# A change to a kernel

A Trainium2 kernel in raw Bass. Each change is traced through the code before it is run; then its result is given, and at the end why.

## The inputs

The reference program's inputs, by name, type and shape:

~~~text
x: float32 [2, 512, 512]
ctx_512: float32 [2, 1024, 128]
g_xattn: float32 [1]
g_ffn: float32 [1]
L0_xattn_Wq: float32 [2048, 512]
L0_xattn_w_kc_q: float32 [16, 128, 384]
L0_xattn_w_kc_kv: float32 [16, 128, 128]
L0_xattn_W_qr: float32 [16, 384, 64]
L0_xattn_W_kr: float32 [16, 128, 64]
L0_xattn_Wo: float32 [512, 2048]
L0_ffn_w1: float32 [2048, 512]
L0_ffn_g1: float32 [512]
L0_ffn_w2: float32 [2048, 512]
L0_ffn_g2: float32 [512]
L0_ffn_w3: float32 [512, 2048]
L0_ffn_g3: float32 [2048]
~~~

## The kernel

This version passes the check below. Parts that the changes do not touch are left out, as marked.

~~~python
from contextlib import ExitStack
import numpy as np
import concourse.bass as bass
from concourse import mybir
ALU = mybir.AluOpType
ACT = mybir.ActivationFunctionType
F32 = mybir.dt.float32
F32R = mybir.dt.float32r
BF16 = mybir.dt.bfloat16
FP8 = mybir.dt.float8e4
I32 = mybir.dt.int32
I16 = mybir.dt.int16
AX_X = mybir.AxisListType.X
P = 128
BATCH, SEQ, DIM = 2, 512, 512
LCTX, DC = 1024, 128
HEADS, HK, DCQ, R = 16, 128, 384, 64
FF = 2048
TOK = BATCH * SEQ
TT = TOK // P
ST = SEQ // P
LT = LCTX // P
DT = DIM // P
QT = DCQ // P
PAIRS = HEADS // 2
UNITS = 2 * HEADS
NF = 512
WPARTS = 4
WHALF = FF // 2
LN_EPS = 1e-05
RMS_EPS = 1e-08
# ... lines 32 to 45 left out
SUM_HALVES, QUANT_HALVES, SUM_PAIRS = 6, 8, 4
# ... lines 47 to 55 left out
        before = task[:2] == ("out", 3)
# ... lines 57 to 80 left out
BANKS = 3
# ... lines 82 to 93 left out
PLACE = {v: {u: PLACE0[v] + i for i, u in enumerate(us)} for v, us in USERS.items()}
# ... lines 95 to 97 left out
def bank_before(variant, user):
    at = PLACE[variant][user] - BANKS
# ... lines 100 to 108 left out
def build(nc, A):
    with ExitStack() as ctx:
        def sb(name, shape, dt=F32):
            return ctx.enter_context(nc.sbuf_tensor(name, shape, dt))
        def pst(name, shape, dt=F32):
            return ctx.enter_context(nc.psum_tensor(name, shape, dt))
        def sem(name):
            return ctx.enter_context(nc.semaphore(name))
        ident = sb("ident", [P, P])
        x_sb = sb("x_sb", [P, TT, DIM])
        small = sb("small", [P, 256])
        wq8 = sb("wq8", [P, 3 * WPARTS, FF], FP8)
        E = sb("E", [P, 2, ST, LCTX])
# ... lines 122 to 135 left out
        minus_half = small[:, 176:184]
# ... lines 137 to 139 left out
        ln2_rstd = small[:, 208:216]
        ln2_nbias = small[:, 216:224]
        ln2_eps = small[:, 224:232]
        ln_nbias = small[:, 248:256]
        ln2_mv = small[:, 232:248].rearrange("p (t c) -> p t c", c=2)
        att = ExitStack()
        def sa(name, shape, dt=F32):
            return att.enter_context(nc.sbuf_tensor(name, shape, dt))
# ... lines 148 to 178 stand in the diff
        qn12 = sb("qn12", [P, 2, 2, DIM], I16)
        q12T = sb("q12T", [P, 2, 2, DT, P], BF16)
# ... lines 181 to 190 stand in the diff
        y_rms = fs[:, 8:16]
        y_am = fs[:, 28:32]
        y_fac = fs[:, 32:36]
        y_deq = fs[:, 36:40]
        h_ms = fs[:, 40:42]
        h_rms = fs[:, 42:44]
        h_am4 = fs[:, 44:52]
# ... lines 198 to 200 left out
        g3 = E[:, 0, 0:2, :].rearrange("p a b -> p (a b)")
        ps_s = pst("ps_s", [P, 2, LCTX])
        ps_ctx = pst("ps_ctx", [P, NF])
        ps_b = pst("ps_b", [P, 3, NF])
        ps_et, ps_side = ps_b[:, 0:2, :], ps_b[:, 2, :]
        ps_s4 = ps_s[:, :, :].rearrange("p a (b c) -> p (a b) c", c=NF)
        halves = E[:, :, :, :].rearrange("p h a b -> p h (a b)")
        xn = halves[:, :, 2 * LCTX:].rearrange("p h (t d) -> p h t d", d=DIM)
        kv_raw = halves[:, :, 0:LCTX].rearrange("p h (l d) -> p h l d", d=DC)
        rot = halves[:, :, LCTX:2 * LCTX].rearrange("p h (l d) -> p h l d", d=DC)
# ... lines 211 to 217 stand in the diff
        kv_ready = [sem("kv0_ready"), sem("kv1_ready")]
        ln_var, ln_bias, rope_pool, kvlo_ready = (sem(n) for n in ("ln_var", "ln_bias", "rope_pool", "kvlo_ready"))
        kvhi_ready, kvt_psum, kvthi_ready, kvt_ready = (
            sem(n) for n in ("kvhi_ready", "kvt_psum", "kvthi_ready", "kvt_ready"))
        gate_ready, mz_zeroed = sem("gate_ready"), sem("mz_zeroed")
        side_done, side_hi, side_freed = sem("side_done"), sem("side_hi"), sem("side_freed")
        wkhi_ready, wk_ready = sem("wkhi_ready"), sem("wk_ready")
        scores_done, max_done, exp_done, inv_done, scaled = (
            sem(n) for n in ("scores_done", "max_done", "exp_done", "inv_done", "scaled"))
        et_done, ethi_done, et_split, pv_done, ctxhi_done, ctx_done = (
            sem(n) for n in ("et_done", "ethi_done", "et_split", "pv_done", "ctxhi_done", "ctx_done"))
        pool_passed, pe_passed, dve_passed, act_passed = (sem(n) for n in ("pool_passed", "pe_passed", "dve_passed", "act_passed"))
        w_taken, w_total, mean_chain, w_tanh_ready, w_tern_ready = (
            sem(n) for n in ("w_taken", "w_total", "mean_chain", "w_tanh_ready", "w_tern_ready"))
# ... lines 232 to 252 left out
        def next_unit(p, w):
            return unit_ahead(p, w, 1)
        y_ready, yg_ready, yam_ready, yms_ready, yrms_ready, yfac_chain, q12_ready, ydeq_ready = (
            sem(n) for n in ("y_ready", "yg_ready", "yam_ready", "yms_ready", "yrms_ready",
                             "yfac_chain", "q12_ready", "ydeq_ready"))
        t12_done, q12T_ready, gate_done, up_done, sil_done, h_done, hg_done, ham_ready = (
            sem(n) for n in ("t12_done", "q12T_ready", "gate_done", "up_done", "sil_done", "h_done", "hg_done",
                             "ham_ready"))
        hms_ready, hms_scaled, hrms_ready, hfac_chain, q3_ready, t3_done, et_free = (
            sem(n) for n in ("hms_ready", "hms_scaled", "hrms_ready", "hfac_chain", "q3_ready",
                             "t3_done", "et_free"))
        hdeq_ready = sem("hdeq_ready")
        mm3_done, side_read, stored, ffn_chain, atanh_dve, atanh_act, ln2_var, ln2_done, ln2_bias = (
            sem(n) for n in ("mm3_done", "side_read", "stored", "ffn_chain", "atanh_dve", "atanh_act", "ln2_var",
                             "ln2_done", "ln2_bias"))
# ... lines 268 to 279 stand in the diff
                    step(2 * j + k, k, mm=True, norm=True, turn=True, quant=True, out=True)
            step(6, 0, mm=True, turn=True, quant=True, out=True)
# ... lines 282 to 375 stand in the diff
                            pe.wait_ge(q3_ready, t - 1)
                        pe.wait_ge(et_free, 2 * t + (a - 5 + ET_FREE0))
                        for b in range(8):
                            last = nc.tensor.transpose(t3[:, a, b, :], qn3[:, k, (8 * a + b) * P:(8 * a + b + 1) * P].bitcast(BF16), identb[:, :])
                        last.then_inc(t3_done, 1)
                if out:
                    pe.wait_ge(et_free, 2 * t + (ET_FREE0 - 2))
                    pe.wait_ge(side_read, t + (SIDE_READ0 - 2))
                    pe.sem_inc(pe_passed, 1)
                    for f in range(FF // P):
                        last = nc.tensor.matmul(ps_side, q3T[:, k, f, :], wq8[:, 2 * DT + f // 4, (f % 4) * NF:(f % 4 + 1) * NF],
                                                start=(f == 0), stop=(f == FF // P - 1))
                    last.then_inc(mm3_done, 1)
            ffn_steps(step, pe.Fori)
        def atanh_act_part(act, i):
            if i == 0:
                act.wait_ge(atanh_dve, 4)
                nc.scalar.activation(f_scr[:, 3:6], f_scr[:, 0:3], ACT.Ln).then_inc(atanh_act, 1)
            else:
                act.wait_ge(atanh_dve, 5)
                nc.scalar.activation(f_scr[:, 6:9], f_atanh, ACT.Tanh).then_inc(atanh_act, 1)
        def norm_act(act, t, k):
            if isinstance(t, int) and t in (-2, 0):
                act.wait_ge(ln2_bias, 1 if t < 0 else 2)
            if not (isinstance(t, int) and t < 0):
# ... lines 401 to 415 stand in the diff
                if norm:
# ... lines 417 to 430 stand in the diff
                        copy_act(q3T[:, k, 8 * a:8 * a + 8, :].rearrange("p c s -> p (c s)"), t3[:, a, :]).then_inc(et_free, 1)
                if quant:
                    if not (isinstance(t, int) and t < 3):
                        act.wait_ge(t3_done, 2 * t - 4)
# ... lines 435 to 446 stand in the diff
            chain_count[0] += 1
            ins.then_inc(ffn_chain, 1)
            dve.wait_ge(ffn_chain, chain_count[0])
        def ln2_stats(dve, i):
            tiles = range(TT)[LN2_GROUPS[i]]
            if i < 2:
                dve.wait_ge(side_freed, side_index(7, "last", ("out", i, 1)) + 1)
            else:
                dve.wait_ge(side_read, SIDE_READ0)
            for t in tiles:
                last = nc.vector.bn_stats(ln_st[:, t, :], x_sb[:, t, :])
            link(dve, last)
            for t in tiles:
                last = nc.vector.bn_aggr(ln2_mv[:, t, :], ln_st[:, t, :])
            link(dve, last)
            cols = LN2_GROUPS[i]
            nc.vector.tensor_scalar(ln2_eps[:, cols], ln2_mv[:, cols, 1], LN_EPS, None, ALU.add).then_inc(ln2_var, 1)
        def ln2_negbias(dve, i):
            cols = LN2_GROUPS[i]
            dve.wait_ge(ln2_done, i + 1)
            nc.vector.scalar_tensor_tensor(ln2_nbias[:, cols], ln2_mv[:, cols, 0], -1.0, ln2_rstd[:, cols], ALU.mult, ALU.mult)\
                .then_inc(ln2_bias, 1)
            link(dve, nc.vector.tensor_tensor(y_ms[:, cols], ln2_rstd[:, cols], ln2_rstd[:, cols], ALU.mult))
            link(dve, nc.vector.tensor_tensor(y_ms[:, cols], y_ms[:, cols], ln2_mv[:, cols, 1], ALU.mult))
            nc.vector.tensor_scalar(y_ms[:, cols], y_ms[:, cols], RMS_EPS, None, ALU.add).then_inc(yms_ready, 1)
        def atanh_part(dve, i):
            one_m, arg = f_scr[:, 9:12], f_scr[:, 0:3]
            if i == 0:
                nc.vector.tensor_scalar(one_m, w_mean, -1.0, 1.0, ALU.mult, ALU.add).then_inc(atanh_dve, 1)
                dve.wait_ge(atanh_dve, 1)
                nc.vector.reciprocal(f_scr[:, 12:15], one_m).then_inc(atanh_dve, 1)
                dve.wait_ge(atanh_dve, 2)
                nc.vector.tensor_scalar(f_scr[:, 15:18], w_mean, 1.0, None, ALU.add).then_inc(atanh_dve, 1)
                dve.wait_ge(atanh_dve, 3)
                nc.vector.tensor_tensor(arg, f_scr[:, 15:18], f_scr[:, 12:15], ALU.mult).then_inc(atanh_dve, 1)
            elif i == 1:
                dve.wait_ge(atanh_act, 1)
                nc.vector.tensor_scalar(f_atanh, f_scr[:, 3:6], 0.5, None, ALU.mult).then_inc(atanh_dve, 1)
                link(dve, nc.vector.tensor_tensor(f_scr[:, 15:18], f_scr[:, 15:18], one_m, ALU.mult))
                link(dve, nc.vector.reciprocal(f_scr[:, 12:15], f_scr[:, 15:18]))
            else:
                dve.wait_ge(atanh_act, 2)
                link(dve, nc.vector.tensor_tensor(f_scr[:, 6:9], w_mean, f_scr[:, 6:9], ALU.subtract))
                link(dve, nc.vector.tensor_tensor(f_scr[:, 6:9], f_scr[:, 6:9], f_scr[:, 12:15], ALU.mult))
                link(dve, nc.vector.tensor_tensor(f_atanh, f_atanh, f_scr[:, 6:9], ALU.add))
                link(dve, nc.vector.tensor_scalar(f_atanh, f_atanh, 1.0 / QMAX, None, ALU.mult))
                link(dve, nc.vector.tensor_scalar(f_w127, f_atanh, g_tanh[:, 1:2], None, ALU.mult))
# ... lines 494 to 501 left out
        def norm_max(dve, t, k):
            dve.wait_ge(yg_ready, 2 * t + 6)
            nc.vector.tensor_reduce(y_am[:, 2 * k:2 * k + 2], yg[:, k, :, :], AX_X, ALU.max,
                                    apply_absolute_value=True).then_inc(yam_ready, 1)
        def norm_quant(dve, t, k):
            dve.wait_ge(yrms_ready, (1 if t < 0 else 2) if isinstance(t, int) and t < 2 else 3)
            dve.wait_ge(yam_ready, t + 3)
            scales(dve, y_am[:, 2 * k:2 * k + 2], fs[:, bass.ds(t + 10, 1)], y_fac[:, 2 * k:2 * k + 2], yfac_chain, 3 * t + 6)
            if not (isinstance(t, int) and t < 0):
                dve.wait_ge(t12_done, t + 1)
            for i in range(2):
                last = nc.vector.tensor_scalar(qn12[:, k, i, :], yg[:, k, i, :], y_fac[:, 2 * k + i:2 * k + i + 1], QMAX,
                                               ALU.mult, ALU.min)
            last.then_inc(q12_ready, 1)
        def norm_deq(dve, t, k):
            if not (isinstance(t, int) and t < 0):
                dve.wait_ge(h_done, 4 * t + 4)
            nc.vector.tensor_tensor(y_deq[:, 2 * k:2 * k + 2], y_am[:, 2 * k:2 * k + 2], f_atanh[:, 0:2], ALU.mult)\
                .then_inc(ydeq_ready, 1)
        def dve_last_outs(dve):
            for s in range(2):
                dve.wait_ge(side_done, LAST_SIDE + s + 1)
                x = x_sb[:, 6 + s, :]
# ... lines 525 to 581 stand in the diff
                    nc.vector.tensor_reduce(h_am[:, n:n + 1], h_am4[:, 4 * n:4 * n + 4], AX_X, ALU.max).then_inc(hfac_chain, 1)
                    dve.wait_ge(hfac_chain, HCH * t - (HCH - 1))
                    scales(dve, h_am[:, n:n + 1], h_rms[:, n:n + 1], h_fac[:, n:n + 1], hfac_chain, HCH * t - (HCH - 1))
# ... lines 585 to 616 stand in the diff
        def load_qw(sp, p):
            sp.dma_start(wkcq_s[:, :, :, :], A["wkcqT"][bass.ds(p, 1)].rearrange("o q h t k -> q (o h) t k")).then_inc(ld_qw, 16)
            sp.dma_start(wqr_s[:, :, :, :], A["wqr"][bass.ds(p, 1)].rearrange("o q h t r -> q (o h) t r")).then_inc(ld_qw, 16)
            sp.dma_start(wq_s[:, :, :], A["wq"][bass.ds(p, 1)].rearrange("o h k d -> k (o h) d")).then_inc(ld_qw, 16)
        def load_kr(sp, p):
            sp.dma_start(wkr_s[:, :, :], A["wkr"][bass.ds(p, 1)].rearrange("o h d r -> d (o h) r")).then_inc(ld_kr, 16)
        def sp_pair(sp, p, variant, mode):
            if variant != "last":
                sp.wait_ge(side_done, 2 if is0(p) else SIDE_PER_PAIR * p + (SIDE_BASE - SIDE_PER_PAIR + ORDER["mid"][("a",)] + 1))
                load_qw(sp, p + 1)
                sp.wait_ge(wk_ready, p + 1)
                load_kr(sp, p + 1)
            if not is0(p):
                sp.wait_ge(side_done, SIDE_PER_PAIR * p + (SIDE_BASE - SIDE_PER_PAIR + ORDER["mid"][("b", 1)] + 1))
            sp.dma_start(wkv_s[:, :, :], A["wkv"][bass.ds(p, 1)].rearrange("o h k d -> k (o h) d")).then_inc(ld_bw, 16)
            sp.dma_start(wo_s[:, :, :], A["woT"][bass.ds(p, 1)].rearrange("o h k d -> k (o h) d")).then_inc(ld_bw, 16)
# ... lines 633 to 642 left out
        def _(sp):
            for b in range(BATCH):
                for t in (ST * b, ST * b + 2):
                    sp.dma_start(x_sb[:, t:t + 2, :], x_dram[:, t:t + 2, :]).then_inc(ld_x[b], 16)
                sp.dma_start(kv_raw[:, b, :, :], ctx_dram[:, b, :, :]).then_inc(ld_ctx[b], 16)
                if b == 0:
                    sp.dma_start(trig, trig_dram).then_inc(ld_ctx[0], 16)
            sp.wait_ge(kv_ready[0], 1)
            sp.wait_ge(kv_ready[1], 1)
            sp_pair(sp, 0, "first", "sum")
            with sp.Fori(1, 4) as p:
                sp_pair(sp, p, "mid", "sum")
            with sp.Fori(4, 7) as p:
# ... lines 656 to 671 stand in the diff
            pool.dma_start(g_raw[:, 1:2], A["g_f"].partition_broadcast(P)).then_inc(ld_gate, 16)
            for b in range(BATCH):
                cols = slice(ST * b, ST * b + ST)
                pool.wait_ge(ln_var, b + 1)
                nc.gpsimd.tensor_tensor(ln_rstd[:, cols], ln_eps[:, cols], minus_half[:, cols], ALU.pow).then_inc(pow_done, 1)
                if b == 0:
                    pool.wait_ge(ld_ctx[0], 32)
                    pool.wait_ge(ld_ctx[1], 16)
                    turn_a, turn_b, scale, add = rope_parts(nc.gpsimd, 1)
# ... lines 681 to 683 left out
                    scale().then_inc(rope_pool, 1)
                    pool.wait_ge(rope_pool, 2)
                    add().then_inc(kv_ready[1], 1)
# ... lines 687 to 692 left out
        def out_matmuls(into, u, s):
            for h in range(2):
                cols = slice((2 * s + h) * P, (2 * s + h + 1) * P)
# ... lines 696 to 699 left out
        def side_matmuls(pe, p, variant, task, into, at=None):
# ... lines 701 to 717 left out
            elif kind == "k":
# ... lines 719 to 722 left out
                cols = slice(j * NF, (j + 1) * NF)
# ... lines 724 to 749 left out
        def score_matmuls(pe, p, w, s):
# ... lines 751 to 754 left out
            for j in range(2):
                cols = slice(j * NF, (j + 1) * NF)
# ... lines 757 to 789 left out
        def pe_pair(pe, p, variant, mean=False):
            for w in range(4):
                tasks = side_tasks(w, variant == "first", variant == "last")
                for c in range(LT):
# ... lines 794 to 805 left out
                    last.then_inc(et_done, 1)
                    ahead, half = SCORE_STEP.get(c, (4, 0))
                    if w + ahead < (4 if variant == "last" else 6) and ahead < 4:
                        if (w + ahead, half) == (2, 0) and not is0(p):
                            pe.wait_ge(side_freed, side_index(p, "mid", max(BATCH1, key=ORDER["mid"].get)) + (1 - SIDE_PER_PAIR))
                        elif (w + ahead, half) == (4, 0):
                            pe.wait_ge(side_freed, side_index(p, variant, max(BATCH0, key=ORDER[variant].get)) + 1)
                        score_matmuls(pe, *unit_ahead(p, w, ahead), half)
                    for back, tile in PV_STEP[c]:
                        if not (variant == "first" and w < back):
                            pv_matmuls(pe, *((p, w - back) if w >= back else (p - 1, 3)), tile)
# ... lines 817 to 822 stand in the diff
                pe.wait_ge(ctx_done, UNITS)
                pe.wait_ge(side_freed, LAST_SIDE)
            out_matmuls(ps_b[:, s % 3, :], 3, s).then_inc(side_done, 1)
        @block.tensor
        def _(pe):
            def task(i):
                side_matmuls(pe, 0, "first", PROLOGUE_TASKS[i], ps_b[:, PRO_BANK[i], :], at=i)
# ... lines 830 to 878 left out
        def copy_act(out, in_):
            return nc.scalar.activation(out, in_, ACT.Copy)
        def side_high(act, p, variant, task, bank_in, at=None):
# ... lines 882 to 884 left out
            if kind == "k":
                _, b, j = task
                cols = slice(j * NF, (j + 1) * NF)
# ... lines 888 to 896 left out
        def exp_tile(act, p, w, t):
            act.wait_ge(max_done, 16 * p + (4 * w + t + 1))
            k = (w % 2) * ST + t
            nc.scalar.activation(E[:, w % 2, t, :], ps_s[:, t % 2, :], ACT.Exp, bias=negmax[:, k:k + 1],
                                 accum_out=rowsum[:, k:k + 1]).then_inc(exp_done, 1)
# ... lines 902 to 904 left out
        def sum_half(act, p, g):
# ... lines 906 to 909 left out
            at = p * 2 + (8 * j + half)
# ... lines 911 to 946 left out
        def _(act):
# ... lines 948 to 972 left out
            for t in range(ST):
# ... lines 974 to 976 left out
                if t in (1, 2):
                    act.wait_ge(ln_bias, 1)
                    for u in (ST, ST + 1) if t == 1 else (ST + 2, ST + 3):
                        nc.scalar.activation(xn[:, 1, u - ST, :], x_sb[:, u, :], ACT.Identity, bias=ln_nbias[:, u:u + 1],
                                             scale=ln_rstd[:, u:u + 1]).then_inc(xn_ready, 1)
# ... lines 982 to 984 left out
            for t, bank_in in zip(range(ST, TT), (ps_ctx[:, :], ps_s4[:, 0, :], ps_s4[:, 1, :], ps_ctx[:, :])):
# ... lines 986 to 989 left out
            kv_high(1)
            act_pair(act, 0, "first", "sum")
            with act.Fori(1, 4) as p:
                act_pair(act, p, "mid", "sum")
# ... lines 994 to 999 stand in the diff
            return nc.vector.tensor_tensor(out, full, hi.bitcast(F32), ALU.subtract)
        def side_low(dve, p, variant, task, bank_in, at=None, hi_at=None):
            kind = task[0]
            if kind in HI_KINDS:
                dve.wait_ge(side_hi, (hi_index(p, variant, task) if at is None else hi_at) + 1)
            else:
                dve.wait_ge(side_done, (side_index(p, variant, task) if at is None else at) + 1)
            if kind == "m":
                nc.vector.tensor_copy(mz[:, 0, 0:R], bank_in[:, 0:R])
                last = nc.vector.tensor_copy(mz[:, 1, R:P], bank_in[:, P:P + R])
            elif kind == "a":
                last = nc.vector.tensor_copy(a_sb[:, :, :].rearrange("p c r -> p (c r)"), bank_in)
            elif kind == "k":
                _, b, j = task
                cols = slice(j * NF, (j + 1) * NF)
# ... lines 1015 to 1038 left out
        def round_half(dve, p, g):
# ... lines 1040 to 1047 left out
            at = p * (WPARTS * FF // 4) + (j * FF // 4 + half * WHALF // 4 - SUM_PAIRS * WPARTS * FF // 4)
# ... lines 1049 to 1079 left out
        def _(dve):
# ... lines 1081 to 1087 left out
            def stats(b):
                cols = slice(ST * b, ST * b + ST)
# ... lines 1090 to 1099 left out
            def kvt_low(g):
                b, hf = divmod(g, 2)
                cols = slice(hf * NF, (hf + 1) * NF)
# ... lines 1103 to 1113 left out
            turn_a, turn_b, scale, add = rope_parts(nc.vector, 0)
# ... lines 1115 to 1196 left out
~~~

## The check

Each version is built for the chip and then run in the instruction-level simulator with its race detector on. The run must end, and the outputs must be finite and agree with the reference within bounds. A version can fail by a data race, a semaphore race, a deadlock, NaN or inf, wrong values, a read of memory that it has not written, or a refusal by the build. The simulator fills memory that was never written with NaN and refuses most reads of bytes that still belong to an earlier tile. The race detector takes semaphore waits and drains, with what follows from them, as order. Queue order serves between TensorE's matmuls and transposes, except in the row-tile case below; on another engine it does not order a compute instruction's write after an earlier compute instruction's read, whatever the distance. It also counts as data races, when nothing orders them, two engines on one PSUM bank and 32-partition quadrant, reads included; two matmuls from different row tiles of one tiling mode into one bank and quadrant; and two Pool instructions in which different Q7 cores both read or both write the same 16 partitions, the cores being counted from each operand's start partition. A wait on an engine's compute instruction covers its earlier compute instructions. Most reads of SBUF or PSUM bytes last written under another tensor's name are refused, padding included.

## Change 1, to the kernel above

~~~diff
--- before.py
+++ after.py
@@ -148,31 +148,31 @@
         xnT = sa("xnT", [P, DT, TOK])
         kvT_hi = sa("kvT_hi", [P, BATCH, LCTX], F32R)
         kvT_lo = sa("kvT_lo", [P, BATCH, LCTX], F32R)
+        k_hi = sa("k_hi", [P, BATCH, LCTX], F32R)
+        k_lo = sa("k_lo", [P, BATCH, LCTX], F32R)
+        q_hi = sa("q_hi", [P, BATCH, SEQ], F32R)
+        q_lo = sa("q_lo", [P, BATCH, SEQ], F32R)
+        wq_s = sa("wq_s", [P, 2, DIM])
+        wkcq_s = sa("wkcq_s", [P, 2, QT, HK])
+        wqr_s = sa("wqr_s", [P, 2, QT, R])
+        w_stage = sa("w_stage", [P, 2, WHALF])
+        w_neg = sa("w_neg", [P, WHALF], BF16)
+        w_tern = sa("w_tern", [P, WHALF], FP8)
+        a_sb = sa("a_sb", [P, DT, P])
+        mz = sa("mz", [P, 2, P])
+        wk_hi = sa("wk_hi", [P, 2, R], F32R)
+        wk_lo = sa("wk_lo", [P, 2, R], F32R)
+        wkr_s = sa("wkr_s", [P, 2, R])
         kv_hi = sa("kv_hi", [P, BATCH, LT, DC], F32R)
         kv_lo = sa("kv_lo", [P, BATCH, LT, DC], F32R)
         et_hi = sa("et_hi", [P, ET_RING, NF], F32R)
         et_lo = sa("et_lo", [P, ET_RING, NF], F32R)
-        k_hi = sa("k_hi", [P, BATCH, LCTX], F32R)
-        k_lo = sa("k_lo", [P, BATCH, LCTX], F32R)
-        q_hi = sa("q_hi", [P, BATCH, SEQ], F32R)
-        q_lo = sa("q_lo", [P, BATCH, SEQ], F32R)
         ctx_hi = sa("ctx_hi", [P, 2, SEQ], F32R)
         ctx_lo = sa("ctx_lo", [P, 2, SEQ], F32R)
-        a_sb = sa("a_sb", [P, DT, P])
-        mz = sa("mz", [P, 2, P])
         b_hi = sa("b_hi", [P, 2, DIM], F32R)
         b_lo = sa("b_lo", [P, 2, DIM], F32R)
-        wk_hi = sa("wk_hi", [P, 2, R], F32R)
-        wk_lo = sa("wk_lo", [P, 2, R], F32R)
-        wq_s = sa("wq_s", [P, 2, DIM])
-        wkcq_s = sa("wkcq_s", [P, 2, QT, HK])
-        wqr_s = sa("wqr_s", [P, 2, QT, R])
         wkv_s = sa("wkv_s", [P, 2, DC])
-        wkr_s = sa("wkr_s", [P, 2, R])
         wo_s = sa("wo_s", [P, 2, DIM])
-        w_stage = sa("w_stage", [P, 2, WHALF])
-        w_neg = sa("w_neg", [P, WHALF], BF16)
-        w_tern = sa("w_tern", [P, WHALF], FP8)
         att.close()
         fs = sb("fs", [P, 64])
         identb = sb("identb", [P, P], BF16)
@@ -181,10 +181,10 @@
         y_f = sb("y_f", [P, 2, DIM])
         yg = sb("yg", [P, 2, 2, DIM])
         g12 = sb("g12", [P, 2, DIM])
-        junk_h = sb("junk_h", [P, FF])
         sil = sb("sil", [P, 2, NF])
         h_f = sb("h_f", [P, 2, FF])
         hg = sb("hg", [P, 2, FF])
+        junk_h = sb("junk_h", [P, FF])
         qn3 = sb("qn3", [P, 2, FF], I16)
         q3T = sb("q3T", [P, 2, FF // P, P], BF16)
         y_ms = fs[:, 0:8]
@@ -211,7 +211,7 @@
         trig = w_stage[:, 0, 0:LT * DC].rearrange("p (c l d) -> p c l d", c=2, d=DC // 2)
         ld_x, ld_ctx = ([sem(n + str(b)) for b in range(BATCH)] for n in ("ld_x", "ld_ctx"))
         ld_const, ld_gate = sem("ld_const"), sem("ld_gate")
-        ld_qw, ld_kr, ld_bw, ld_g = (sem(n) for n in ("ld_qw", "ld_kr", "ld_bw", "ld_g"))
+        ld_qw, ld_kr, ld_bw, ld_g, ld_g3 = (sem(n) for n in ("ld_qw", "ld_kr", "ld_bw", "ld_g", "ld_g3"))
         ld_w = [sem("ld_w0"), sem("ld_w1")]
         dve_pro, pow_done, xn_ready, xnt_psum, xnt_copied = (
             sem(n) for n in ("dve_pro", "pow_done", "xn_ready", "xnt_psum", "xnt_copied"))
@@ -268,12 +268,8 @@
         HC = FF // NF
         HCH = 4
         T3_AT = (1, 2)
-        def turn_at(t):
-            return 3 if isinstance(t, int) and t == 0 else 0
         SIDE_READ0, ET_FREE0 = 1, 2
         def ffn_steps(step, loop):
-            step(-1, 1, turn=True)
-            step(0, 0, mm=True, norm=True, turn=True)
             step(1, 1, mm=True, norm=True, turn=True, quant=True)
             with loop(1, 3) as j:
                 for k in (0, 1):
@@ -282,94 +278,132 @@
             step(7, 1, mm=True, quant=True, out=True)
             step(8, 0, quant=True, out=True)
             step(9, 1, out=True)
+        STATS_AT = {(1, 7): 0, (2, 7): 1}
+        NEGBIAS_AT = {(2, 1): 0, (3, 2): 1}
+        NORM_AT = {(2, 2): (-2, 0), (2, 3): (-1, 1), (3, 4): (0, 0)}
+        ROWMAX_AT = {(2, 5): (-2, 0), (3, 1): (-1, 1)}
+        ROWQUANT_AT = {(2, 6): (-2, 0), (3, 2): (-1, 1)}
+        ATANH_DVE_AT = {(2, 1): 0, (2, 7): 1, (3, 0): 2}
+        ATANH_ACT_AT = {(2, 6): 0, (2, 7): 1}
+        ROWDEQ_AT = {(3, 0): (-2, 0), (3, 2): (-1, 1)}
+        TURN_AT = {(3, 0): (-1, 1), (3, 3): (0, 0)}
+        TURNED_AT = {(3, 1): (-1, 1), (3, 4): (0, 0)}
+        GATE_UP_AT = {(3, 2): 0, (3, 4): 1, (3, 5): 2, (3, 7): 3}
+        SILU_AT = {(3, 3): 0, (3, 5): 1, (3, 6): 2}
+        PRODUCT_AT = {(3, 3): 0, (3, 5): 1, (3, 6): 2}
+        HMAX_AT = {(3, 5): 0, (3, 7): 1}
         LN2_GROUPS = (slice(0, 2), slice(2, ST), slice(ST, TT))
         def t12_bank(t):
-            return (ps_s4[:, 3, :] if isinstance(t, int) and t < 0 else ps_ctx[:, :]).bitcast(BF16)
+            return (ps_s4[:, 3, :] if isinstance(t, int) and t < 1 else ps_ctx[:, :]).bitcast(BF16)
         def x_tile(t):
             return x_sb[:, bass.ds(t, 1), :].rearrange("p o d -> p (o d)")
         def ffn_sp(sp):
-            sp.wait_ge(et_done, LT * (UNITS - 2) + 1)
+            sp.wait_ge(et_done, LT * (UNITS - 3) + 1)
             sp.dma_start(g12[:, 0, :], A["g1"].partition_broadcast(P)).then_inc(ld_g, 16)
             sp.dma_start(g12[:, 1, :], A["g2"].partition_broadcast(P)).then_inc(ld_g, 16)
             sp.wait_ge(et_done, LT * (UNITS - 1))
-            sp.dma_start(g3, A["g3"].partition_broadcast(P)).then_inc(ld_g, 16)
+            sp.dma_start(g3, A["g3"].partition_broadcast(P)).then_inc(ld_g3, 16)
             with sp.Fori(0, TT) as t:
                 sp.wait_ge(side_read, t + (SIDE_READ0 + 1))
                 sp.dma_start(out_dram[:, bass.ds(t, 1), :], x_sb[:, bass.ds(t, 1), :]).then_inc(stored, 16)
             sp.wait_ge(stored, 16 * TT)
+        def ln2_root(pool, i):
+            cols = LN2_GROUPS[i]
+            pool.wait_ge(ln2_var, i + 1)
+            nc.gpsimd.tensor_tensor(ln2_rstd[:, cols], ln2_eps[:, cols], minus_half[:, cols], ALU.pow).then_inc(ln2_done, 1)
+        def rms_root(pool, i):
+            cols = LN2_GROUPS[i]
+            pool.wait_ge(yms_ready, i + 1)
+            nc.gpsimd.tensor_tensor(y_rms[:, cols], y_ms[:, cols], minus_half[:, cols], ALU.pow).then_inc(yrms_ready, 1)
+        def normed(pool, t, k):
+            if not (isinstance(t, int) and t < 0):
+                pool.wait_ge(q12_ready, t + 1)
+            pool.wait_ge(y_ready, t + 3)
+            for i in range(2):
+                nc.gpsimd.tensor_tensor(yg[:, k, i, :], y_f[:, k, :], g12[:, i, :], ALU.mult).then_inc(yg_ready, 1)
+        def gain(pool, t, k, c):
+            cols = slice(c * NF, (c + 1) * NF)
+            if c == 0 and not (isinstance(t, int) and t < 2):
+                pool.wait_ge(q3_ready, t - 1)
+            pool.wait_ge(h_done, 4 * t + (c + 1))
+            nc.gpsimd.tensor_tensor(hg[:, k, cols], h_f[:, k, cols], g3[:, cols], ALU.mult).then_inc(hg_done, 1)
+        def hidden_root(pool, t, k):
+            ms = h_ms[:, k:k + 1]
+            pool.wait_ge(hms_ready, t + 1)
+            pool.sem_inc(pool_passed, 1)
+            nc.gpsimd.tensor_scalar(ms, ms, 1.0 / FF, RMS_EPS, ALU.mult, ALU.add).then_inc(hms_scaled, 1)
+            pool.wait_ge(hms_scaled, t + 1)
+            nc.gpsimd.tensor_tensor(h_rms[:, k:k + 1], ms, minus_half[:, 0:1], ALU.pow).then_inc(hrms_ready, 1)
+        def ffn_pool_early(pool, t):
+            if t == 1:
+                rms_root(pool, 0)
+                pool.wait_ge(ld_g, 32)
+                normed(pool, -2, 0)
+            elif t == 3:
+                normed(pool, -1, 1)
+                ln2_root(pool, 1)
+                rms_root(pool, 1)
         def ffn_pool(pool):
-            def ln2_root(i):
-                cols = LN2_GROUPS[i]
-                pool.wait_ge(ln2_var, i + 1)
-                nc.gpsimd.tensor_tensor(ln2_rstd[:, cols], ln2_eps[:, cols], minus_half[:, cols], ALU.pow).then_inc(ln2_done, 1)
-            def rms_root(i):
-                cols = LN2_GROUPS[i]
-                pool.wait_ge(yms_ready, i + 1)
-                nc.gpsimd.tensor_tensor(y_rms[:, cols], y_ms[:, cols], minus_half[:, cols], ALU.pow).then_inc(yrms_ready, 1)
-            def inv_root(ms, scaled_sem, ready_sem, n, out, t):
-                pool.sem_inc(pool_passed, 1)
-                nc.gpsimd.tensor_scalar(ms, ms, 1.0 / n, RMS_EPS, ALU.mult, ALU.add).then_inc(scaled_sem, 1)
-                pool.wait_ge(scaled_sem, t + 1)
-                nc.gpsimd.tensor_tensor(out, ms, minus_half[:, 0:1], ALU.pow).then_inc(ready_sem, 1)
-            def normed(t, k):
-                if not (isinstance(t, int) and t < 0):
-                    pool.wait_ge(q12_ready, t + 1)
-                pool.wait_ge(y_ready, t + 3)
-                for i in range(2):
-                    nc.gpsimd.tensor_tensor(yg[:, k, i, :], y_f[:, k, :], g12[:, i, :], ALU.mult).then_inc(yg_ready, 1)
             def step(t, k, mm=False, norm=False, turn=False, quant=False, out=False):
                 if norm:
-                    normed(t, k)
+                    normed(pool, t, k)
                 for c in range(HC if mm else 0):
-                    if mm:
-                        cols = slice(c * NF, (c + 1) * NF)
-                        if c == 0 and not (isinstance(t, int) and t < 2):
-                            pool.wait_ge(q3_ready, t - 1)
-                        pool.wait_ge(h_done, 4 * t + (c + 1))
-                        nc.gpsimd.tensor_tensor(hg[:, k, cols], h_f[:, k, cols], g3[:, cols], ALU.mult).then_inc(hg_done, 1)
+                    gain(pool, t, k, c)
+                    if c == 1 and isinstance(t, int) and t == 1:
+                        ln2_root(pool, 2)
                 if mm:
-                    pool.wait_ge(hms_ready, t + 1)
-                    inv_root(h_ms[:, k:k + 1], hms_scaled, hrms_ready, FF, h_rms[:, k:k + 1], t)
-                if isinstance(t, int) and t == 0:
-                    ln2_root(2)
+                    hidden_root(pool, t, k)
                 if isinstance(t, int) and t == 1:
-                    rms_root(2)
-            ln2_root(0)
-            rms_root(0)
-            ln2_root(1)
-            rms_root(1)
-            pool.wait_ge(ld_g, 48)
-            normed(-2, 0)
-            normed(-1, 1)
+                    rms_root(pool, 2)
+            pool.wait_ge(ld_g3, 16)
+            gain(pool, 0, 0, 0)
+            gain(pool, 0, 0, 1)
+            normed(pool, 0, 0)
+            gain(pool, 0, 0, 2)
+            gain(pool, 0, 0, 3)
+            hidden_root(pool, 0, 0)
             ffn_steps(step, pool.Fori)
+        def gate_up(pe, t, k, c):
+            cols = slice(c * NF, (c + 1) * NF)
+            early = isinstance(t, int) and t == 0
+            pe.wait_ge(q12T_ready, 2 if early and c == 1 else t + 1)
+            if not (early and c < 2):
+                pe.wait_ge(h_done, 4 * t + (c - 1))
+            pe.sem_inc(pe_passed, 1)
+            for i, done in ((0, gate_done), (1, up_done)):
+                for d in range(DT):
+                    last = nc.tensor.matmul(ps_s4[:, 2 * i + c % 2, :], q12T[:, k, i, d, :],
+                                            wq8[:, DT * i + d, cols], start=(d == 0), stop=(d == DT - 1))
+                last.then_inc(done, 1)
+        def turn_rows(pe, t, k):
+            pe.wait_ge(q12_ready, t + 2)
+            if not (isinstance(t, int) and t < 0):
+                pe.wait_ge(q12T_ready, t + 1)
+            t12 = t12_bank(t).rearrange("p (i c s) -> p i c s", i=2, c=DT)
+            for i in range(2):
+                for d in range(DT):
+                    last = nc.tensor.transpose(t12[:, i, d, :], qn12[:, 1 - k, i, d * P:(d + 1) * P].bitcast(BF16), identb[:, :])
+            last.then_inc(t12_done, 1)
+        def ffn_pe_early(pe, w, c):
+            if (w, c) in TURN_AT:
+                if TURN_AT[w, c][0] < 0:
+                    pe.wait_ge(exp_done, ST * UNITS)
+                turn_rows(pe, *TURN_AT[w, c])
+            if (w, c) in GATE_UP_AT:
+                if GATE_UP_AT[w, c] == 0:
+                    pe.wait_ge(w_taken, 48)
+                gate_up(pe, 0, 0, GATE_UP_AT[w, c])
         def ffn_pe(pe):
-            pe.wait_ge(w_taken, 48)
             t3 = ps_et.rearrange("p a b -> p (a b)").bitcast(BF16).rearrange("p (a c s) -> p a c s", a=2, c=8)
             def step(t, k, mm=False, norm=False, turn=False, quant=False, out=False):
                 for c in range(HC):
                     if mm:
-                        cols = slice(c * NF, (c + 1) * NF)
-                        pe.wait_ge(q12T_ready, t + 1)
-                        if not (isinstance(t, int) and t == 0 and c < 2):
-                            pe.wait_ge(h_done, 4 * t + (c - 1))
-                        pe.sem_inc(pe_passed, 1)
-                        for i, done in ((0, gate_done), (1, up_done)):
-                            for d in range(DT):
-                                last = nc.tensor.matmul(ps_s4[:, 2 * i + c % 2, :], q12T[:, k, i, d, :],
-                                                        wq8[:, DT * i + d, cols], start=(d == 0), stop=(d == DT - 1))
-                            last.then_inc(done, 1)
-                    if isinstance(t, int) and t == 0 and c == 0:
+                        gate_up(pe, t, k, c)
+                    if isinstance(t, int) and t == 1 and c == 0:
                         for s in range(2):
                             pe_last_out(pe, s)
-                    if turn and c == turn_at(t):
-                        pe.wait_ge(q12_ready, t + 2)
-                        if not (isinstance(t, int) and t < 0):
-                            pe.wait_ge(q12T_ready, t + 1)
-                        t12 = t12_bank(t).rearrange("p (i c s) -> p i c s", i=2, c=DT)
-                        for i in range(2):
-                            for d in range(DT):
-                                last = nc.tensor.transpose(t12[:, i, d, :], qn12[:, 1 - k, i, d * P:(d + 1) * P].bitcast(BF16), identb[:, :])
-                        last.then_inc(t12_done, 1)
+                    if turn and c == 0:
+                        turn_rows(pe, t, k)
                     if out and c in T3_AT:
                         a = T3_AT.index(c)
                         if a == 0:
@@ -401,15 +435,29 @@
                 act.wait_ge(yg_ready, 2 * t + 2)
             nc.scalar.activation(y_f[:, k, :], x_tile(t + 2), ACT.Identity, bias=small[:, bass.ds(t + 218, 1)],
                                  scale=small[:, bass.ds(t + 210, 1)]).then_inc(y_ready, 1)
+        def silu(act, t, k, c):
+            if c == 0:
+                act.wait_ge(ydeq_ready, t + 1)
+            act.wait_ge(gate_done, 4 * t + (c + 1))
+            nc.scalar.activation(sil[:, c % 2, :], ps_s4[:, c % 2, :], ACT.Silu,
+                                 scale=y_deq[:, 2 * k:2 * k + 1]).then_inc(sil_done, 1)
+        def turned_rows(act, t, k):
+            act.wait_ge(t12_done, t + 2)
+            copy_act(q12T[:, 1 - k, :, :, :].rearrange("p i c s -> p (i c s)"), t12_bank(t).bitcast(I16)).then_inc(q12T_ready, 1)
+        def hidden_square(act, t, k):
+            if not (isinstance(t, int) and t < 1):
+                act.wait_ge(hms_ready, t)
+            act.wait_ge(h_done, 4 * t + 4)
+            nc.scalar.activation(junk_h[:, :], h_f[:, k, :], ACT.Square, accum_out=h_ms[:, k:k + 1]).then_inc(hms_ready, 1)
         def ffn_act_early(act, w, c):
-            if w == 2 and c == 7:
-                norm_act(act, -2, 0)
-            elif w == 3 and c == 2:
-                norm_act(act, -1, 1)
-            elif w == 3 and c == 4:
-                atanh_act_part(act, 0)
-            elif w == 3 and c == 7:
-                atanh_act_part(act, 1)
+            if (w, c) in TURNED_AT:
+                turned_rows(act, *TURNED_AT[w, c])
+            if (w, c) in NORM_AT:
+                norm_act(act, *NORM_AT[w, c])
+            if (w, c) in ATANH_ACT_AT:
+                atanh_act_part(act, ATANH_ACT_AT[w, c])
+            if (w, c) in SILU_AT:
+                silu(act, 0, 0, SILU_AT[w, c])
         def ffn_act(act):
             t3 = ps_et.rearrange("p a b -> p (a b)").bitcast(I16).rearrange("p (a c) -> p a c", a=2)
             def step(t, k, mm=False, norm=False, turn=False, quant=False, out=False):
@@ -417,14 +465,9 @@
                     norm_act(act, t, k)
                 for c in range(HC):
                     if mm:
-                        if c == 0:
-                            act.wait_ge(ydeq_ready, t + 1)
-                        act.wait_ge(gate_done, 4 * t + (c + 1))
-                        nc.scalar.activation(sil[:, c % 2, :], ps_s4[:, c % 2, :], ACT.Silu,
-                                             scale=y_deq[:, 2 * k:2 * k + 1]).then_inc(sil_done, 1)
-                    if turn and c == turn_at(t):
-                        act.wait_ge(t12_done, t + 2)
-                        copy_act(q12T[:, 1 - k, :, :, :].rearrange("p i c s -> p (i c s)"), t12_bank(t).bitcast(I16)).then_inc(q12T_ready, 1)
+                        silu(act, t, k, c)
+                    if turn and c == 0:
+                        turned_rows(act, t, k)
                     if out and c in T3_AT:
                         a = T3_AT.index(c)
                         act.wait_ge(t3_done, 2 * t + (a - 3))
@@ -435,12 +478,10 @@
                     act.wait_ge(hfac_chain, HCH * t)
                     nc.scalar.activation(qn3[:, 1 - k, :], hg[:, 1 - k, :], ACT.Copy, scale=h_fac[:, 1 - k:2 - k]).then_inc(q3_ready, 1)
                 if mm:
-                    if not (isinstance(t, int) and t < 1):
-                        act.wait_ge(hms_ready, t)
-                    act.wait_ge(h_done, 4 * t + 4)
-                    nc.scalar.activation(junk_h[:, :], h_f[:, k, :], ACT.Square, accum_out=h_ms[:, k:k + 1]).then_inc(hms_ready, 1)
+                    hidden_square(act, t, k)
                 if isinstance(t, int) and t == 1:
                     act.wait_ge(ln2_bias, 3)
+            hidden_square(act, 0, 0)
             ffn_steps(step, act.Fori)
         chain_count = [0]
         def link(dve, ins):
@@ -525,57 +566,50 @@
                 nc.vector.scalar_tensor_tensor(x, ps_b[:, s % 3, :], g_tanh[:, 0:1], x, ALU.mult, ALU.add)\
                     .then_inc(side_freed if s == 0 else side_read, 1)
             dve.sem_inc(et_free, ET_FREE0)
+        def product(dve, t, k, c):
+            cols = slice(c * NF, (c + 1) * NF)
+            if c == 0 and not (isinstance(t, int) and t < 2):
+                dve.wait_ge(hms_ready, t - 1)
+                dve.wait_ge(hg_done, 4 * t - 4)
+            dve.wait_ge(up_done, 4 * t + (c + 1))
+            dve.wait_ge(sil_done, 4 * t + (c + 1))
+            nc.vector.scalar_tensor_tensor(h_f[:, k, cols], ps_s4[:, 2 + c % 2, :], y_deq[:, 2 * k + 1:2 * k + 2],
+                                           sil[:, c % 2, :], ALU.mult, ALU.mult).then_inc(h_done, 1)
+        def chunk_max(dve, t, k, c):
+            dve.wait_ge(hg_done, 4 * t + (c + 1))
+            nc.vector.tensor_reduce(h_am4[:, 4 * k + c:4 * k + c + 1], hg[:, k, c * NF:(c + 1) * NF], AX_X,
+                                    ALU.max, apply_absolute_value=True).then_inc(ham_ready, 1)
         def ffn_dve_early(dve, w, c):
-            if w == 2 and c == 5:
-                ln2_stats(dve, 0)
-            elif w == 2 and c == 6:
-                ln2_negbias(dve, 0)
-                nc.vector.tensor_copy(identb[:, :], ident[:, :])
-                atanh_part(dve, 0)
-            elif w == 2 and c == 7:
-                ln2_stats(dve, 1)
-            elif w == 3 and c == 0:
-                ln2_negbias(dve, 1)
-            elif w == 3 and c == 4:
-                norm_max(dve, -2, 0)
-                norm_quant(dve, -2, 0)
-            elif w == 3 and c == 6:
-                atanh_part(dve, 1)
-            elif w == 3 and c == 7:
-                atanh_part(dve, 2)
-                norm_deq(dve, -2, 0)
+            at = (w, c)
+            if at in STATS_AT:
+                ln2_stats(dve, STATS_AT[at])
+            if at in NEGBIAS_AT:
+                ln2_negbias(dve, NEGBIAS_AT[at])
+                if NEGBIAS_AT[at] == 0:
+                    nc.vector.tensor_copy(identb[:, :], ident[:, :])
+            if at in ATANH_DVE_AT:
+                atanh_part(dve, ATANH_DVE_AT[at])
+            if at in ROWMAX_AT:
+                norm_max(dve, *ROWMAX_AT[at])
+            if at in ROWQUANT_AT:
+                norm_quant(dve, *ROWQUANT_AT[at])
+            if at in ROWDEQ_AT:
+                norm_deq(dve, *ROWDEQ_AT[at])
+            if at in PRODUCT_AT:
+                product(dve, 0, 0, PRODUCT_AT[at])
+            if at in HMAX_AT:
+                chunk_max(dve, 0, 0, HMAX_AT[at])
         def ffn_dve(dve):
             def step(t, k, mm=False, norm=False, turn=False, quant=False, out=False):
                 n = 1 - k
-                def product(c):
-                    cols = slice(c * NF, (c + 1) * NF)
-                    if c == 0 and not (isinstance(t, int) and t < 2):
-                        dve.wait_ge(hms_ready, t - 1)
-                        dve.wait_ge(hg_done, 4 * t - 4)
-                    dve.wait_ge(up_done, 4 * t + (c + 1))
-                    dve.wait_ge(sil_done, 4 * t + (c + 1))
-                    nc.vector.scalar_tensor_tensor(h_f[:, k, cols], ps_s4[:, 2 + c % 2, :], y_deq[:, 2 * k + 1:2 * k + 2],
-                                                   sil[:, c % 2, :], ALU.mult, ALU.mult).then_inc(h_done, 1)
-                def chunk_max(c):
-                    dve.wait_ge(hg_done, 4 * t + (c + 1))
-                    nc.vector.tensor_reduce(h_am4[:, 4 * k + c:4 * k + c + 1], hg[:, k, c * NF:(c + 1) * NF], AX_X,
-                                            ALU.max, apply_absolute_value=True).then_inc(ham_ready, 1)
                 if mm:
-                    if not (isinstance(t, int) and t < 0):
-                        dve.wait_ge(ydeq_ready, t + 1)
-                    product(0)
-                    if isinstance(t, int) and t == 0:
+                    dve.wait_ge(ydeq_ready, t + 1)
+                    product(dve, t, k, 0)
+                    if isinstance(t, int) and t == 1:
                         dve_last_outs(dve)
-                if isinstance(t, int) and t == 1:
-                    ln2_negbias(dve, 2)
-                if mm:
-                    product(1)
-                    if isinstance(t, int) and t == 0:
-                        norm_max(dve, -1, 1)
-                        norm_quant(dve, -1, 1)
-                        norm_deq(dve, -1, 1)
-                    else:
-                        chunk_max(0)
+                        ln2_stats(dve, 2)
+                    product(dve, t, k, 1)
+                    chunk_max(dve, t, k, 0)
                 if quant:
                     dve.wait_ge(hrms_ready, t)
                     dve.wait_ge(ham_ready, 4 * t)
@@ -585,32 +619,33 @@
                     if not (isinstance(t, int) and t < 2):
                         dve.wait_ge(side_read, t + (SIDE_READ0 - 2))
                     nc.vector.tensor_tensor(h_deq[:, n:n + 1], h_am[:, n:n + 1], f_w127[:, 2:3], ALU.mult).then_inc(hdeq_ready, 1)
-                if norm and not (isinstance(t, int) and t == 0):
+                if norm:
                     norm_max(dve, t, k)
                 if mm:
-                    product(2)
-                    if isinstance(t, int) and t == 0:
-                        chunk_max(0)
-                    chunk_max(1)
-                if mm:
-                    product(3)
-                    if isinstance(t, int) and t == 0:
-                        norm_max(dve, t, k)
+                    product(dve, t, k, 2)
+                    chunk_max(dve, t, k, 1)
+                    product(dve, t, k, 3)
                 if norm:
                     norm_quant(dve, t, k)
                 if mm:
-                    chunk_max(2)
+                    chunk_max(dve, t, k, 2)
                 if norm:
                     norm_deq(dve, t, k)
-                if isinstance(t, int) and t == 0:
-                    ln2_stats(dve, 2)
                 if mm:
-                    chunk_max(3)
+                    chunk_max(dve, t, k, 3)
+                if isinstance(t, int) and t == 1:
+                    ln2_negbias(dve, 2)
                 if out:
                     dve.wait_ge(mm3_done, t - 1)
                     dve.wait_ge(hdeq_ready, t - 1)
                     x = x_tile(t - 2)
                     nc.vector.scalar_tensor_tensor(x, ps_side, h_deq[:, k:k + 1], x, ALU.mult, ALU.add).then_inc(side_read, 1)
+            product(dve, 0, 0, 3)
+            norm_max(dve, 0, 0)
+            norm_quant(dve, 0, 0)
+            chunk_max(dve, 0, 0, 2)
+            norm_deq(dve, 0, 0)
+            chunk_max(dve, 0, 0, 3)
             ffn_steps(step, dve.Fori)
         def halves_before(p, mode):
             return SUM_HALVES * p if mode == "sum" else QUANT_HALVES * p + (SUM_HALVES - QUANT_HALVES) * SUM_PAIRS
@@ -656,16 +691,20 @@
                 sp_pair(sp, p, "mid", "quant")
             sp_pair(sp, 7, "last", None)
             ffn_sp(sp)
-        def pool_unit(pool, p, w):
+        def pool_unit(pool, p, w, last=False):
             for t in range(ST):
                 e = E[:, w % 2, t, :]
                 k = (w % 2) * ST + t
                 pool.wait_ge(inv_done, 16 * p + (4 * w + t + 1))
                 pool.sem_inc(pool_passed, 1)
                 nc.gpsimd.tensor_scalar(e, e, rowinv[:, k:k + 1], 1.0, ALU.mult, ALU.mult).then_inc(scaled, 1)
+                if last:
+                    ffn_pool_early(pool, t)
         def pool_pair(pool, p, last=False):
             for w in range(4 - last):
-                pool_unit(pool, *next_unit(p, w))
+                if last and w == 2:
+                    ln2_root(pool, 0)
+                pool_unit(pool, *next_unit(p, w), last=last and w == 2)
         @block.gpsimd
         def _(pool):
             pool.dma_start(g_raw[:, 0:1], A["g_x"].partition_broadcast(P)).then_inc(ld_gate, 16)
@@ -817,6 +856,8 @@
                     if c in tasks:
                         wait_bank(pe, p, variant, tasks[c])
                         side_matmuls(pe, p, variant, tasks[c], ps_b[:, bank_of(variant, tasks[c]), :])
+                    if variant == "last":
+                        ffn_pe_early(pe, w, c)
         def pe_last_out(pe, s):
             if s == 0:
                 pe.wait_ge(et_split, LT * UNITS)
@@ -994,6 +1035,7 @@
             with act.Fori(4, 7) as p:
                 act_pair(act, p, "mid", "quant")
             act_pair(act, 7, "last", None)
+            silu(act, 0, 0, 3)
             ctx_high(act, 7, 3)
             ffn_act(act)
         def lo_part(out, full, hi):
~~~

### Trace

1. Hunks in diff order.
 - Attention tensors are reordered and `junk_h` moves behind `hg`, so the FFN buffers overlay different attention bytes.
 - `ld_g3` is split from `ld_g`.
 - `turn_at` and FFN steps -1 and 0 are dropped; tables of (unit, column) places are added; `t12_bank` gives `ps_s4[:, 3]` for t < 1.
 - `ffn_sp` loads g12 a unit earlier.
 - Pool helpers are lifted out, and `ffn_pool_early` runs inside `pool_unit`.
 - PE: `gate_up`, `turn_rows` and `ffn_pe_early`. ACT: `silu`, `turned_rows`, `hidden_square`. DVE: `product`, `chunk_max`, with a tile-0 head before the steps.

2. Overlay, in bytes per partition from the start of the attention stack.
 - Attention: xnT 0–16384, kvT_hi to 24576, kvT_lo to 32768, k_hi to 40960, k_lo to 49152, q_hi to 53248, q_lo to 57344, wq_s to 61440, wkcq_s to 64512, wqr_s to 66048, w_stage to 74240, w_neg to 76288, w_tern to 77312, a_sb to 79360, mz to 80384, wk_hi, wk_lo and wkr_s to 81920, kv_hi to 90112.
 - FFN: fs 0–256, identb to 512, qn12 to 4608, q12T to 8704, y_f to 12800, yg to 20992, g12 to 25088, sil to 29184, h_f to 45568, hg to 61952, junk_h to 70144, qn3 to 78336, q3T to 86528.
 - The set of tensors is unchanged, so there is no growth.

3. Is a live attention tensor overwritten?
 - fs through g12 lie on xnT and kvT, which feed the q and k tasks. The wait for pair 7's batch-1 operands subtracts SIDE_PER_PAIR, so it names a previous-pair task. g12 waits for `et_done` 8·29+1 = 233, inside unit (7,1), after those PE reads.
 - h_f chunk 1 is 31232–33280 and touches k_hi, which the last scores read. `product(1)` waits for `up_done` 2. PE raised it after `pe.wait_ge(exp_done, ST * UNITS)`, so all scores are finished.
 - hg chunks 0 to 3 lie on k_lo, q_hi and q_lo, behind `h_done`. junk_h touches w_stage, behind `h_done` 4, hence behind `w_taken` 48.
 - q3T reaches kv_hi, but its first write follows `pe_last_out`, which waits for `ctx_done` UNITS, so PV is over. The overlay closes.

4. PSUM banks 0–3 of ps_s4.
 - (3,0): the transpose goes to bank 3 after `exp_done` 128. ACT copies it out at (3,1), `q12T_ready` 1.
 - (3,2): gate/up chunk 0 goes to banks 0 and 2.
 - (3,3): the second transpose goes to bank 3 after `q12T_ready` 1; ACT copies it out at (3,4), `q12T_ready` 2.
 - (3,4): chunk 1 goes to banks 1 and 3, with `2 if early and c == 1` holding it for that copy.
 - (3,5): chunk 2 waits for `h_done` 1. (3,7): chunk 3 waits for `h_done` 2. Step 1, chunk 0 waits for `h_done` 3.
 - Each reuse follows the DVE product, which follows `sil_done`, so both readers are out. `turn_rows(1)` into ps_ctx comes after `pe_last_out` in the same column, hence after `ctx_done`. No bank conflict remains.

5. Can Pool's early work hang the attention?
 - `ln2_root(0)` runs before scaling unit (7,3) and waits for `ln2_var` 1 from DVE at (1,7). DVE waits there for `side_freed` of ("out",0,1). Task columns are in lines left out. `ln2_stats(1)` needs ("out",1,1) at (2,7) in the passing code, one unit later at the same column, which is consistent.
 - After tile 1 of unit 3, Pool waits for `yms_ready` 1 (DVE (2,1)), `ld_g` 32 and `y_ready` 1 (ACT (2,2)). None of these needs tile 2 scaled.
 - Conversely DVE at (2,5) waits for `yg_ready` 2, so the reciprocal of tile 1 of unit 3 must be issued earlier on DVE. Its column is in lines left out. Printed lines show no contradiction, but this is a residual risk.
 - After tile 3 no scaling is left to block: `normed(-1)` takes `y_ready` 2 (ACT (2,3)), `ln2_root(1)` takes `ln2_var` 2 (DVE (2,7)), and `rms_root(1)` takes `yms_ready` 2 (DVE (3,2)).

6. Unit 3 as a chain of waits.
 - DVE (2,6) gives `q12_ready` 1 for PE (3,0). DVE (3,0) finishes atanh from `atanh_act` 2 (ACT (2,7)), then `norm_deq(-2)`, in that order within the function.
 - ACT (3,3) `silu` 0 has `ydeq_ready` 1 and `gate_done` 1; DVE (3,3) follows with `h_done` 1; Pool's gain takes `ld_g3` 16.
 - The g3 load waits for `et_done` 248, so E[:, 0] of unit (7,2) has been read.
 - DVE (3,5) `chunk_max` waits for `hg_done` 1. Pool reaches it once DVE passes (3,2). There is no cycle.
 - `w_taken` 48: 4·6 + 3·8 = 48 halves end with pair 6, since pair 7 has mode None.

7. Removed `wait_ge(ydeq_ready, 1)` before DVE's tile-0 product: is y_deq read too soon? ACT's `silu` 0 waits for `ydeq_ready` 1, and DVE waits for its `sil_done` 1. The Trainium skill warns that a Vector read-after-write on the same engine needs a semaphore; this chain supplies one.

8. DVE write-after-read in the new head.
 - `norm_max(0)` rewrites y_am[0:2], read by `norm_deq(-2)`; the same `sil_done` chain orders that.
 - y_fac and qn12[0] are rewritten after `yg_ready` 6 (Pool had `q12_ready` 1) and `t12_done` 1.
 - `norm_deq(0)` waits for `h_done` 4, past the last readers of y_deq[0:2].
 - y_am[2:4] in step 1 follows `ydeq_ready` 2.
 - identb is read by PE after `q12_ready` 1, whose wait covers the earlier DVE copy.

9. sil: `silu` 2 rewrites half 0 after `gate_done` 3, and PE had `h_done` 1. `silu` 3 likewise has `h_done` 2 behind it. It precedes `ctx_high`, while DVE's head waits for `sil_done` 4; no loop forms.

10. First step, t = 1.
 - DVE `quant` waits for `hrms_ready` 1 and `ham_ready` 4: maxima from (3,5), (3,7) and two in the head, total 4.
 - `dve_last_outs` then `ln2_stats(2)` waits for `side_read` 1, so tiles 6 and 7 are written. Pool's `ln2_root(2)` comes after gain chunk 1 (`h_done` 6), which DVE gives after the stats.
 - `ln2_negbias(2)` closes the step and frees `rms_root(2)`; ACT waits for `ln2_bias` 3 before the tile-4 norm.
 - Middle trip t = 4 uses the old counts: `h_done` 4·4+(c−1), `q12T_ready` 5. The last mm, t = 7, ends at `h_done` 32. Totals are preserved because tile 0 still contributes four of each.

11. Forecast: no printed line yields a race, stale byte or wait cycle. The riskiest new access is the bank-3 transpose at (3,0) over score banks, closed by `pe.wait_ge(exp_done, ST * UNITS)`. The remaining doubt is a hang through unprinted column positions at (1,7) and (2,5). A pass is expected.

Verdict before the run: it passes the check (chance of passing: 80 in 100).

### Result

The version passed the check.

## Why change 1 passed

A near version failed with a semaphore race:

~~~text
SemaphoreRace: SP (I-310) increments semaphore 109:ld_g from 32 to 48 and is not ordered after Pool (I-537)'s wait for it >= 32, which can be met by SP (I-307) (incremented it to 16), SP (I-308) (incremented it to 32) and also by SP (I-308) (incremented it to 32) and this update: on hardware the wait may pass after either.
~~~

From that version to this one:

~~~diff
--- before.py
+++ after.py
@@ -212,5 +212,5 @@
         ld_x, ld_ctx = ([sem(n + str(b)) for b in range(BATCH)] for n in ("ld_x", "ld_ctx"))
         ld_const, ld_gate = sem("ld_const"), sem("ld_gate")
-        ld_qw, ld_kr, ld_bw, ld_g = (sem(n) for n in ("ld_qw", "ld_kr", "ld_bw", "ld_g"))
+        ld_qw, ld_kr, ld_bw, ld_g, ld_g3 = (sem(n) for n in ("ld_qw", "ld_kr", "ld_bw", "ld_g", "ld_g3"))
         ld_w = [sem("ld_w0"), sem("ld_w1")]
         dve_pro, pow_done, xn_ready, xnt_psum, xnt_copied = (
@@ -303,5 +303,5 @@
             sp.dma_start(g12[:, 1, :], A["g2"].partition_broadcast(P)).then_inc(ld_g, 16)
             sp.wait_ge(et_done, LT * (UNITS - 1))
-            sp.dma_start(g3, A["g3"].partition_broadcast(P)).then_inc(ld_g, 16)
+            sp.dma_start(g3, A["g3"].partition_broadcast(P)).then_inc(ld_g3, 16)
             with sp.Fori(0, TT) as t:
                 sp.wait_ge(side_read, t + (SIDE_READ0 + 1))
@@ -356,5 +356,5 @@
                 if isinstance(t, int) and t == 1:
                     rms_root(pool, 2)
-            pool.wait_ge(ld_g, 48)
+            pool.wait_ge(ld_g3, 16)
             gain(pool, 0, 0, 0)
             gain(pool, 0, 0, 1)
~~~

The weakest place is the new early use of g1 and g2. Pool now runs `pool.wait_ge(ld_g, 32)` while scaling unit (7,3), and `normed(pool, -2, 0)` then reads `g12`. What keeps it right is `.then_inc(ld_g3, 16)` on the g3 load, with Pool's separate `pool.wait_ge(ld_g3, 16)` before the first `gain`. On `ld_g` only the g1 and g2 loads remain, 16 each, so 32 is the full count.

The near version left g3 on `ld_g` and differs only in those three places. SP issues g3 after `et_done` 8·31 = 248, which needs transposes through unit (7,2) and nothing of Pool's wait in unit (7,3). The message names exactly this: SP (I-310) takes `ld_g` from 32 to 48, "not ordered after Pool (I-537)'s wait for it >= 32".

The old kernel was safe with one semaphore because its only printed wait was `pool.wait_ge(ld_g, 48)`, the total of all three loads.

The rule comes from the message. The DMA page of the Trainium skill supports it: DMAs in flight on one semaphore can fill each other's count. So on a chip the near version might have read unfinished `g12` (not run).

The trace in hindsight. No single step decided the pass; steps 3, 4, 6 and 7 close the overlay, bank 3, the wait chain and `y_deq`. The real semaphore risk was barely touched: step 1 notes "`ld_g3` is split from `ld_g`", and step 5 uses "`ld_g` 32" only to ask whether Pool can hang, never which increments can meet that wait. Step 5 rested partly on left-out task columns ("which is consistent") and the unprinted column of the reciprocal. The pass settles those hang doubts at (1,7) and (2,5) for the simulator. Step 3 names "fs through g12" and passes over `sil`, which lies at 25088–29184 on `kvT_lo`.

To carry over. When a change adds an earlier wait for part of a semaphore's total, list every DMA that increments that semaphore and check that any beyond the awaited count are ordered after the wait or after the increments it counts, or use another semaphore.
